# Splitting the per-group embedding quantisation in two on VectorE, and moving the row statistics and the norm factors later in the pipelined turn

A Trainium2 kernel in raw Bass, reviewed for correctness before it was run.

## The reference

~~~python
import numpy as np
import jax
import jax.numpy as jnp
def _softmax(x, axis=-1):
    return jax.nn.softmax(x, axis=axis)
def _gelu(x):
    return jax.nn.gelu(x, approximate=True)
def _silu(x):
    return jax.nn.silu(x)
def _sigmoid(x):
    return jax.nn.sigmoid(x)
def _layernorm(x, axis=-1, eps=1e-05):
    m = jnp.mean(x, axis=axis, keepdims=True)
    v = jnp.var(x, axis=axis, keepdims=True)
    return (x - m) / jnp.sqrt(v + eps)
def _scatter_add(tgt, idx, src, axis=0):
    return tgt.at[idx].add(src)
def _segment_sum(src, seg, n):
    return jax.ops.segment_sum(src, seg, n)
kernel_name = 'mk_lm_tower_d1_tok_ids1024_r4_bd6b4f'
def setup_inputs(seed: int=0):
    np.random.seed(seed)
    _w = jnp.asarray
    def _rec_inputs():
        import jax
        import jax.numpy as jnp
        _rk = jax.random.key(seed)
        x = jax.random.randint(jax.random.fold_in(_rk, 1), (64, 128), 0, 50257, jnp.int32)
        return x
    x = _rec_inputs()
    def _L0_tok_setup():
        import jax, jax.numpy as jnp
        import numpy as np
        TIER_BITS = [16, 8, 6, 4]
        def quantize_ste(x, bits):
            if bits >= 16:
                return x
            max_val = float(2 ** (bits - 1) - 1)
            scale = jnp.maximum(jnp.max(jnp.abs(x)), 1e-08) / max_val
            x_q = jnp.clip(jnp.round(x / scale), -max_val, max_val) * scale
            return x + jax.lax.stop_gradient(x_q - x)
        key = jax.random.key(seed)
        ks = jax.random.split(key, 6)
        dim = 256
        sizes = [64, 512 - 64, 4096 - 512, 50257 - 4096]
        tws = [jax.random.normal(ks[i], (sizes[i], dim), dtype=jnp.float32) * 0.02 for i in range(4)]
        input_ids = jax.random.randint(ks[4], (8, 512), 0, 50257, dtype=jnp.int64)
        return {'input_ids': input_ids, 'tw0': tws[0], 'tw1': tws[1], 'tw2': tws[2], 'tw3': tws[3], 'ts0': jnp.ones((1, dim), jnp.float32) * 0.1, 'ts1': jnp.ones((1, dim), jnp.float32) * 0.1, 'ts2': jnp.ones((1, dim), jnp.float32) * 0.1, 'ts3': jnp.ones((1, dim), jnp.float32) * 0.1}
    _L0_tok_all = _L0_tok_setup()
    _L0_tok_in = {k: v for k, v in _L0_tok_all.items() if k in ('tw0', 'tw1', 'tw2', 'tw3', 'ts0', 'ts1', 'ts2', 'ts3')}
    del _L0_tok_all
    def _L0_attn_setup():
        import jax, jax.numpy as jnp
        import numpy as np
        B_, L_, D_ = (2, 1024, 256)
        E_ = 2
        DIN = E_ * D_
        P_ = 64
        H_ = DIN // P_
        N_ = 16
        K_ = 4
        DPROJ = 2 * DIN + 2 * N_ + H_
        CONVD = DIN + 2 * N_
        def rms(x, w, eps=1e-06):
            return x * jax.lax.rsqrt(jnp.mean(x * x, -1, keepdims=True) + eps) * w
        def mixer(x, in_proj_w, conv_w, conv_b, A_param, dt_bias, D_skip, out_proj_w, out_proj_b):
            b, l, _ = x.shape
            proj = x @ in_proj_w.T
            zgate, u, Bc, Cc, dt = jnp.split(proj, [DIN, 2 * DIN, 2 * DIN + N_, 2 * DIN + 2 * N_], axis=-1)
            xBC = jnp.concatenate([u, Bc, Cc], -1)
            xt = jnp.pad(xBC.transpose(0, 2, 1), ((0, 0), (0, 0), (K_ - 1, 0)))
            conv = jax.lax.conv_general_dilated(xt, conv_w, (1,), 'VALID', feature_group_count=CONVD, dimension_numbers=('NCH', 'OIH', 'NCH'))
            xBC = jax.nn.silu(conv.transpose(0, 2, 1) + conv_b)
            u, Bc, Cc = jnp.split(xBC, [DIN, DIN + N_], axis=-1)
            Bc = Bc * jax.lax.rsqrt(jnp.sum(Bc * Bc, -1, keepdims=True) + 1e-06)
            Cc = Cc * jax.lax.rsqrt(jnp.sum(Cc * Cc, -1, keepdims=True) + 1e-06)
            dt = jax.nn.softplus(dt + dt_bias)
            A = jax.nn.relu(A_param)[None, :, None, :]
            uh = u.reshape(b, l, H_, P_)
            def step(carry, inp):
                z, y = carry
                dt_t, B_t, C_t, u_t = inp
                d = dt_t[:, :, None, None]
                Bu = u_t[..., None] * B_t[:, None, None, :]
                z = (z + d * (Bu - A * y)) / (1.0 + d * d * A)
                y = y + d * z
                out = jnp.einsum('bhpn,bn->bhp', y, C_t)
                return ((z, y), out)
            z0 = jnp.zeros((b, H_, P_, N_), x.dtype)
            seq = (dt.transpose(1, 0, 2), Bc.transpose(1, 0, 2), Cc.transpose(1, 0, 2), uh.transpose(1, 0, 2, 3))
            _, ys = jax.lax.scan(step, (z0, jnp.zeros_like(z0)), seq)
            yout = ys.transpose(1, 0, 2, 3) + D_skip[None, None, :, None] * uh
            yout = yout.reshape(b, l, DIN) * jax.nn.silu(zgate)
            return yout @ out_proj_w.T + out_proj_b
        def block_forward(x, norm1_w, in_proj_w, conv_w, conv_b, A_param, dt_bias, D_skip, out_proj_w, out_proj_b, norm2_w, fc1_w, fc1_b, fc2_w, fc2_b):
            x = x + mixer(rms(x, norm1_w), in_proj_w, conv_w, conv_b, A_param, dt_bias, D_skip, out_proj_w, out_proj_b)
            h = rms(x, norm2_w)
            h = jax.nn.gelu(h @ fc1_w.T + fc1_b, approximate=True)
            return x + h @ fc2_w.T + fc2_b
        key = jax.random.key(seed)
        ks = jax.random.split(key, 16)
        s = lambda i, shape, sc=1.0: jax.random.normal(ks[i], shape, jnp.float32) * sc
        return dict(x=s(0, (B_, L_, D_)), norm1_w=jnp.ones((D_,), jnp.float32), in_proj_w=s(1, (DPROJ, D_), D_ ** (-0.5)), conv_w=s(2, (CONVD, 1, K_), 0.3), conv_b=jnp.zeros((CONVD,), jnp.float32), A_param=jax.random.uniform(ks[3], (H_, N_), jnp.float32), dt_bias=s(4, (H_,), 0.2) - 3.0, D_skip=s(5, (H_,), 0.1) + 1.0, out_proj_w=s(6, (D_, DIN), DIN ** (-0.5)), out_proj_b=jnp.zeros((D_,), jnp.float32), norm2_w=jnp.ones((D_,), jnp.float32), fc1_w=s(7, (4 * D_, D_), D_ ** (-0.5)), fc1_b=jnp.zeros((4 * D_,), jnp.float32), fc2_w=s(8, (D_, 4 * D_), (4 * D_) ** (-0.5)), fc2_b=jnp.zeros((D_,), jnp.float32))
    _L0_attn_all = _L0_attn_setup()
    _L0_attn_in = {k: v for k, v in _L0_attn_all.items() if k in ('norm1_w', 'in_proj_w', 'conv_w', 'conv_b', 'A_param', 'dt_bias', 'D_skip', 'out_proj_w', 'out_proj_b', 'norm2_w', 'fc1_w', 'fc1_b', 'fc2_w', 'fc2_b')}
    del _L0_attn_all
    def _L0_ffn_setup():
        import jax, jax.numpy as jnp
        import numpy as np
        EPS = 1e-05
        key = jax.random.key(seed)
        kx, kw, kb = jax.random.split(key, 3)
        B, S, K, N = (8, 2048, 256, 256)
        x = jax.random.normal(kx, (B, S, K), dtype=jnp.float32)
        W = jax.random.normal(kw, (N, K), dtype=jnp.float32) * 0.02
        weight_scale = jnp.maximum(jnp.max(jnp.abs(W), axis=1, keepdims=True) / 127.0, EPS)
        weight_int8 = jnp.clip(jnp.round(W / weight_scale), -128, 127).astype(jnp.int8)
        bias = jax.random.normal(kb, (N,), dtype=jnp.float32) * 0.01
        return {'x': x, 'weight_int8': weight_int8, 'weight_scale': weight_scale, 'bias': bias}
    _L0_ffn_all = _L0_ffn_setup()
    _L0_ffn_in = {k: v for k, v in _L0_ffn_all.items() if k in ('weight_int8', 'weight_scale', 'bias')}
    del _L0_ffn_all
    return {'x': x, 'L0_tok_tw0': _L0_tok_in['tw0'], 'L0_tok_tw1': _L0_tok_in['tw1'], 'L0_tok_tw2': _L0_tok_in['tw2'], 'L0_tok_tw3': _L0_tok_in['tw3'], 'L0_tok_ts0': _L0_tok_in['ts0'], 'L0_tok_ts1': _L0_tok_in['ts1'], 'L0_tok_ts2': _L0_tok_in['ts2'], 'L0_tok_ts3': _L0_tok_in['ts3'], 'L0_attn_norm1_w': _L0_attn_in['norm1_w'], 'L0_attn_in_proj_w': _L0_attn_in['in_proj_w'], 'L0_attn_conv_w': _L0_attn_in['conv_w'], 'L0_attn_conv_b': _L0_attn_in['conv_b'], 'L0_attn_A_param': _L0_attn_in['A_param'], 'L0_attn_dt_bias': _L0_attn_in['dt_bias'], 'L0_attn_D_skip': _L0_attn_in['D_skip'], 'L0_attn_out_proj_w': _L0_attn_in['out_proj_w'], 'L0_attn_out_proj_b': _L0_attn_in['out_proj_b'], 'L0_attn_norm2_w': _L0_attn_in['norm2_w'], 'L0_attn_fc1_w': _L0_attn_in['fc1_w'], 'L0_attn_fc1_b': _L0_attn_in['fc1_b'], 'L0_attn_fc2_w': _L0_attn_in['fc2_w'], 'L0_attn_fc2_b': _L0_attn_in['fc2_b'], 'L0_ffn_weight_int8': _L0_ffn_in['weight_int8'], 'L0_ffn_weight_scale': _L0_ffn_in['weight_scale'], 'L0_ffn_bias': _L0_ffn_in['bias']}
def reference(x, L0_tok_tw0, L0_tok_tw1, L0_tok_tw2, L0_tok_tw3, L0_tok_ts0, L0_tok_ts1, L0_tok_ts2, L0_tok_ts3, L0_attn_norm1_w, L0_attn_in_proj_w, L0_attn_conv_w, L0_attn_conv_b, L0_attn_A_param, L0_attn_dt_bias, L0_attn_D_skip, L0_attn_out_proj_w, L0_attn_out_proj_b, L0_attn_norm2_w, L0_attn_fc1_w, L0_attn_fc1_b, L0_attn_fc2_w, L0_attn_fc2_b, L0_ffn_weight_int8, L0_ffn_weight_scale, L0_ffn_bias):
    import jax
    import jax.numpy as jnp
    def _L0_tok_ref(input_ids, tw0, tw1, tw2, tw3, ts0, ts1, ts2, ts3):
        import jax, jax.numpy as jnp
        import numpy as np
        TIER_BITS = [16, 8, 6, 4]
        def quantize_ste(x, bits):
            if bits >= 16:
                return x
            max_val = float(2 ** (bits - 1) - 1)
            scale = jnp.maximum(jnp.max(jnp.abs(x)), 1e-08) / max_val
            x_q = jnp.clip(jnp.round(x / scale), -max_val, max_val) * scale
            return x + jax.lax.stop_gradient(x_q - x)
        tws = [tw0, tw1, tw2, tw3]
        tss = [ts0, ts1, ts2, ts3]
        table = jnp.concatenate([quantize_ste(tws[i] * tss[i], TIER_BITS[i]) for i in range(4)], axis=0)
        return jnp.take(table, input_ids, axis=0)
    def _L0_attn_ref(x, norm1_w, in_proj_w, conv_w, conv_b, A_param, dt_bias, D_skip, out_proj_w, out_proj_b, norm2_w, fc1_w, fc1_b, fc2_w, fc2_b):
        import jax, jax.numpy as jnp
        import numpy as np
        B_, L_, D_ = (2, 1024, 256)
        E_ = 2
        DIN = E_ * D_
        P_ = 64
        H_ = DIN // P_
        N_ = 16
        K_ = 4
        DPROJ = 2 * DIN + 2 * N_ + H_
        CONVD = DIN + 2 * N_
        def rms(x, w, eps=1e-06):
            return x * jax.lax.rsqrt(jnp.mean(x * x, -1, keepdims=True) + eps) * w
        def mixer(x, in_proj_w, conv_w, conv_b, A_param, dt_bias, D_skip, out_proj_w, out_proj_b):
            b, l, _ = x.shape
            proj = x @ in_proj_w.T
            zgate, u, Bc, Cc, dt = jnp.split(proj, [DIN, 2 * DIN, 2 * DIN + N_, 2 * DIN + 2 * N_], axis=-1)
            xBC = jnp.concatenate([u, Bc, Cc], -1)
            xt = jnp.pad(xBC.transpose(0, 2, 1), ((0, 0), (0, 0), (K_ - 1, 0)))
            conv = jax.lax.conv_general_dilated(xt, conv_w, (1,), 'VALID', feature_group_count=CONVD, dimension_numbers=('NCH', 'OIH', 'NCH'))
            xBC = jax.nn.silu(conv.transpose(0, 2, 1) + conv_b)
            u, Bc, Cc = jnp.split(xBC, [DIN, DIN + N_], axis=-1)
            Bc = Bc * jax.lax.rsqrt(jnp.sum(Bc * Bc, -1, keepdims=True) + 1e-06)
            Cc = Cc * jax.lax.rsqrt(jnp.sum(Cc * Cc, -1, keepdims=True) + 1e-06)
            dt = jax.nn.softplus(dt + dt_bias)
            A = jax.nn.relu(A_param)[None, :, None, :]
            uh = u.reshape(b, l, H_, P_)
            def step(carry, inp):
                z, y = carry
                dt_t, B_t, C_t, u_t = inp
                d = dt_t[:, :, None, None]
                Bu = u_t[..., None] * B_t[:, None, None, :]
                z = (z + d * (Bu - A * y)) / (1.0 + d * d * A)
                y = y + d * z
                out = jnp.einsum('bhpn,bn->bhp', y, C_t)
                return ((z, y), out)
            z0 = jnp.zeros((b, H_, P_, N_), x.dtype)
            seq = (dt.transpose(1, 0, 2), Bc.transpose(1, 0, 2), Cc.transpose(1, 0, 2), uh.transpose(1, 0, 2, 3))
            _, ys = jax.lax.scan(step, (z0, jnp.zeros_like(z0)), seq)
            yout = ys.transpose(1, 0, 2, 3) + D_skip[None, None, :, None] * uh
            yout = yout.reshape(b, l, DIN) * jax.nn.silu(zgate)
            return yout @ out_proj_w.T + out_proj_b
        def block_forward(x, norm1_w, in_proj_w, conv_w, conv_b, A_param, dt_bias, D_skip, out_proj_w, out_proj_b, norm2_w, fc1_w, fc1_b, fc2_w, fc2_b):
            x = x + mixer(rms(x, norm1_w), in_proj_w, conv_w, conv_b, A_param, dt_bias, D_skip, out_proj_w, out_proj_b)
            h = rms(x, norm2_w)
            h = jax.nn.gelu(h @ fc1_w.T + fc1_b, approximate=True)
            return x + h @ fc2_w.T + fc2_b
        return block_forward(x, norm1_w, in_proj_w, conv_w, conv_b, A_param, dt_bias, D_skip, out_proj_w, out_proj_b, norm2_w, fc1_w, fc1_b, fc2_w, fc2_b)
    def _L0_ffn_ref(x, weight_int8, weight_scale, bias):
        import jax, jax.numpy as jnp
        import numpy as np
        EPS = 1e-05
        B, S, K = x.shape
        x2 = x.reshape(-1, K)
        x_scale = jnp.maximum(jnp.abs(x2).max() / 127.0, EPS)
        x_int8 = jnp.clip(jnp.round(x2 / x_scale), -128, 127).astype(jnp.int8)
        acc_i32 = jax.lax.dot_general(x_int8, weight_int8.T, dimension_numbers=(((1,), (0,)), ((), ())), preferred_element_type=jnp.int32)
        out = acc_i32.astype(jnp.float32) * x_scale * weight_scale.T
        out = out + bias
        return out.reshape(B, S, -1)
    h = _L0_tok_ref(x, L0_tok_tw0, L0_tok_tw1, L0_tok_tw2, L0_tok_tw3, L0_tok_ts0, L0_tok_ts1, L0_tok_ts2, L0_tok_ts3)
    h = h + _L0_attn_ref(_layernorm(h, axis=-1), L0_attn_norm1_w, L0_attn_in_proj_w, L0_attn_conv_w, L0_attn_conv_b, L0_attn_A_param, L0_attn_dt_bias, L0_attn_D_skip, L0_attn_out_proj_w, L0_attn_out_proj_b, L0_attn_norm2_w, L0_attn_fc1_w, L0_attn_fc1_b, L0_attn_fc2_w, L0_attn_fc2_b)
    h = h + _L0_ffn_ref(_layernorm(h, axis=-1), L0_ffn_weight_int8, L0_ffn_weight_scale, L0_ffn_bias)
    return h
_drawn_inputs = setup_inputs
def setup_inputs(seed=0):
    import zlib
    import numpy as np
    out = dict(_drawn_inputs(seed))
    spreads = {'L0_tok_ts0': (0.10000000149011612, 0.6),
     'L0_tok_ts1': (0.10000000149011612, 0.6),
     'L0_tok_ts2': (0.10000000149011612, 0.2),
     'L0_tok_ts3': (0.10000000149011612, 0.2),
     'L0_attn_norm1_w': (1.0, 0.2),
     'L0_attn_conv_b': (0.0, 0.1),
     'L0_attn_out_proj_b': (0.0, 0.1),
     'L0_attn_norm2_w': (1.0, 0.2),
     'L0_attn_fc1_b': (0.0, 0.1),
     'L0_attn_fc2_b': (0.0, 0.1)}
    factors = {'L0_ffn_bias': 5.59}
    for name, (base, spread) in spreads.items():
        noise = np.random.default_rng([zlib.crc32(name.encode()), seed]).standard_normal(out[name].shape)
        drawn = base * np.exp(spread * noise) if base else spread * noise
        out[name] = jnp.asarray(drawn.astype(out[name].dtype))
    for name, factor in factors.items():
        out[name] = (out[name] * factor).astype(out[name].dtype)
    return out
~~~

## The kernel before

This version passed the check below.

Parts that the change does not touch are left out, as marked.

~~~python
from contextlib import ExitStack
import concourse.bass as bass
from concourse import mybir
from concourse.alu_op_type import AluOpType as ALU
ACT = mybir.ActivationFunctionType
AX = mybir.AxisListType
F32 = mybir.dt.float32
BF16 = mybir.dt.bfloat16
I32 = mybir.dt.int32
I8 = mybir.dt.int8
P = 128
SEQS, LEN, D = 64, 128, 256
KD = D // P
G = 4
GROUPS = SEQS // G
TOK = G * LEN
DIN, NST, HEADS, HP = 512, 16, 8, 64
UT = DIN // P
FF = 4 * D
FT = FF // P
SMALL = 2 * NST + HEADS
TAPS = 4
HG = 2
CH = 2
CL = LEN // CH
SC = G * CH
LANES = HG * SC
TIERS = [0, 64, 512, 4096, 50257]
LEVELS = [0.0, 127.0, 31.0, 7.0]
# ... lines 30 to 32 left out
STREAM = 24
TILES3 = ROWS3 // STREAM
RING = 3
GATHERS = 8
MAGIC = 12582912.0
RSQRT_SEED = 1597463007.0
DOWN40, DOWN80 = 2.0 ** -40, 2.0 ** -80
COLUMNS = (("a_eff", HG), ("omega", HG), ("neg_omega", HG), ("inv_a", HG), ("norm1", KD), ("norm2", KD),
           ("bc_tap", TAPS), ("bc_bias", 1), ("dt_bias", 1), ("u_tap", UT * TAPS), ("u_bias", UT), ("d_skip", UT),
           ("fc1_bias", FT), ("part0", 1), ("part1", 1), ("neg_part0", 1), ("eps6", 1), ("inv_levels", 4))
WIDTH = sum(n for _, n in COLUMNS)
# ... lines 44 to 48 left out
def build(nc, a, out):
    with ExitStack() as ctx:
        def sb(name, shape, dt=F32):
            return ctx.enter_context(nc.sbuf_tensor(name, shape, dt))
        def sem(name):
            return ctx.enter_context(nc.semaphore(name))
# ... lines 55 to 65 left out
        norm_sum = sb("norm_sum", [2 * NST, P])
        causal = sb("causal", [P, CH, CL])
        head_blk = sb("head_blk", [P, 4])
        cols = sb("cols", [P, WIDTH])
# ... lines 70 to 84 left out
        bank = [ctx.enter_context(nc.psum_tensor(f"bank{i}", [P, 512], F32)) for i in range(8)]
# ... lines 86 to 103 left out
        with ExitStack() as part:
            def tmp(name, shape, dt=F32):
                return part.enter_context(nc.sbuf_tensor(name, shape, dt))
# ... lines 107 to 132 left out
            QUADS = SEQS // 4
            block = part.enter_context(nc.Block())
            @block.sync
            def _(sp):
# ... lines 137 to 140 left out
                sp.dma_start(ident[:], a["ident"]).then_inc(const_in, 16)
                for n, (src, np_, nr, _) in enumerate(tiles):
                    if n >= RING:
                        sp.wait_ge(tile_read, n - RING + 1)
# ... lines 145 to 194 left out
            def _(dve):
# ... lines 196 to 222 left out
                def scale_tokens(upto):
                    while scaled[0] < upto:
# ... lines 225 to 229 left out
                        scaled[0] += 1
                for n, (_, np_, nr, tier) in enumerate(tiles):
                    dve.wait_ge(rows_in[n % RING], 16 * (n // RING + 1))
                    dve.tensor_reduce(tilemax[0:np_, n % 2, :], ring[n % RING][0:np_, 0:nr, :].rearrange("p r c -> p c r"),
# ... lines 234 to 281 left out
        LEAD = 3
        stage = ctx.enter_context(ExitStack())
        def sb(name, shape, dt=F32):
            return stage.enter_context(nc.sbuf_tensor(name, shape, dt))
# ... lines 286 to 296 left out
        bcd = sb("bcd", [SMALL, TOK])
        X2 = sb("X2", [P, CL, 2, LANES])
        Gs = sb("Gs", [P, CL + 1, 2, LANES])
        stp = sb("stp", [P, 2, LANES])
        rm = sb("rm", [P, CL, LANES])
        d_rep = sb("d_rep", [P, HG, TOK])
        b_rep = sb("b_rep", [P, TOK])
        c_rep = sb("c_rep", [P, TOK])
        bk = sb("bk", [P, CL, LANES])
        ends = sb("ends", [P, 4, SC])
        rm_end = sb("rm_end", [P, SC])
        Kf = sb("Kf", [P, HG * G, 2 * P])
        Qf = sb("Qf", [P, HG, TOK])
        qbd = [sb(f"qbd{i}", [P, CH, 4, CL]) for i in range(2)]
        MT = [sb(f"MT{i}", [P, CH, 4, CL]) for i in range(2)]
        uT = sb("uT", [P, UT, TOK])
# ... lines 313 to 317 left out
        eps5 = sb("eps5", [P, G])
        eps6 = sb("eps6", [P, G])
        st3 = sb("st3", [P, G, 6])
        mv3 = sb("mv3", [P, G, 2])
        mx3 = sb("mx3", [P, G])
        scan_rows = nc.dram_tensor("scan_rows", (SMALL, TOK), F32, kind="Internal").ap()
        begun = sem("begun")
        quant = signal("quant", 5 * G)
        bn = signal("bn", G)
        ln = signal("ln", 6)
        xr_ready = signal("xr_ready", G)
        xr_T = signal("xr_T", KD)
        xT_ready = signal("xT_ready", KD)
        small_mm = signal("small_mm", 1)
        tap0 = signal("tap0", 1)
        dt_in = signal("dt_in", 2)
        cv = signal("cv", TAPS - 1)
        bc_silu = signal("bc_silu", 1)
        bc_sq = signal("bc_sq", 1)
        dt_act = signal("dt_act", 2)
        ss_mm = signal("ss_mm", 1)
        nrm_act = signal("nrm_act", 2)
        nrm_dve = signal("nrm_dve", 3)
        d_ready = signal("d_ready", 1)
        bc_ready = signal("bc_ready", 1)
        d_stored = signal("d_stored", 16)
        bc_stored = signal("bc_stored", 16)
        d_in = signal("d_in", 16 * 4 * HG)
        b_in = signal("b_in", 16 * 2 * 4)
        c_in = signal("c_in", 16 * 2 * 4)
        x_ready = signal("x_ready", 4)
        bk_ready = signal("bk_ready", HG)
        rec = signal("rec", 2 * CL)
        sq_ready = signal("sq_ready", 1)
        kq = signal("kq", 11)
        inverted = signal("inverted", 1)
        k_ready = signal("k_ready", 3)
        q_ready = signal("q_ready", HG)
        u_mm = signal("u_mm", UT)
        u_tap0 = signal("u_tap0", UT)
        u_cv = signal("u_cv", UT * (TAPS - 1))
        u_ready = signal("u_ready", UT)
        z_mm = signal("z_mm", UT)
        z_ready = signal("z_ready", UT)
        u_T = signal("u_T", G)
        utok_ready = signal("utok_ready", G)
        stats_held = signal("stats_held", 2)
        xl_dve = signal("xl_dve", G)
        xl_ready = signal("xl_ready", 1)
        qbd_ready = signal("qbd_ready", 4 * HG * G)
        s_mm = signal("s_mm", HG * G)
        m_ready = signal("m_ready", HG * G)
        y_mm = signal("y_mm", HG * G)
        gate1 = signal("gate1", UT)
        yg_ready = signal("yg_ready", UT)
        o_mm = signal("o_mm", 2)
        x2_ready = signal("x2_ready", 2)
        ssq_ready = signal("ssq_ready", G)
        rsq = signal("rsq", 12)
        xm_ready = signal("xm_ready", G)
        xm_T = signal("xm_T", KD)
        xmT_ready = signal("xmT_ready", KD)
        f1_mm = signal("f1_mm", FT)
        gelu = signal("gelu", FT)
        f2_mm = signal("f2_mm", FT + 1)
        hx = signal("hx", 2)
        h2_ready = signal("h2_ready", 2)
        stats3 = signal("stats3", G)
        bn3 = signal("bn3", G)
        mu3_ready = signal("mu3_ready", 1)
        ln3 = signal("ln3", 2)
        x3 = signal("x3", G)
        mx = signal("mx", 2)
        def since(g, n=1):
            return not isinstance(g, int) or g >= n
        def chunks(ap):
            return ap.rearrange("p (s t) -> p t s", t=CL)
        def dve_quantise(dve, g):
            tk = lambda i, j: tok[:, i, bass.ds(g * G + j, 1)]
            v = lambda j: MT[j // 2][:].rearrange("p c h t -> p (c h t)")[:, (j % 2) * D:(j % 2 + 1) * D]
            if since(g, 3):
                dve.wait_ge(y_mm.sem, y_mm.at(g - 3))
            steps = (
                lambda j: dve.tensor_scalar(v(j), rows(g, j), tk(0, j), MAGIC, ALU.mult, ALU.add),
                lambda j: dve.tensor_scalar(v(j), v(j), tk(2, j), tk(3, j), ALU.min, ALU.max),
                lambda j: dve.tensor_scalar(v(j), v(j), MAGIC, tk(1, j), ALU.subtract, ALU.mult),
                lambda j: dve.tensor_tensor(v(j), v(j), rows(g, j), ALU.subtract),
                lambda j: dve.scalar_tensor_tensor(rows(g, j), v(j), tk(4, j), rows(g, j), ALU.mult, ALU.add))
            for n, step in enumerate(steps):
                for j in range(G):
                    if n and j % 2 == 0:
                        dve.wait_ge(quant.sem, quant.at(g, (n - 1) * G + j + 2))
                    step(j).then_inc(quant.sem, 1)
        def dve_row_stats(dve, g):
            dve.drain()
            for j in range(G):
                dve.bn_stats(st[:, j, :], rows(g, j))
            dve.drain()
            for j in range(G):
                dve.bn_aggr(mv[:, j, :], st[:, j, :]).then_inc(bn.sem, 1)
        def pool_norm_factors(pool, g):
            pool.wait_ge(bn.sem, bn.at(g))
            var = mv[:, :, 1]
            if since(g):
                pool.wait_ge(stats_held.sem, stats_held.at(g - 1))
                pool.wait_ge(xr_ready.sem, xr_ready.at(g - 1))
            pool.tensor_tensor(lnst[:, 0, :], var, eps5[:], ALU.add).then_inc(ln.sem, 1)
            pool.wait_ge(ln.sem, ln.at(g, 1))
            pool.tensor_tensor(lnst[:, 1, :], lnst[:, 0, :], half[:, 0:G], ALU.pow).then_inc(ln.sem, 1)
            pool.wait_ge(ln.sem, ln.at(g, 2))
            pool.tensor_tensor(lnst[:, 2, :], lnst[:, 1, :], lnst[:, 1, :], ALU.mult).then_inc(ln.sem, 1)
            pool.wait_ge(ln.sem, ln.at(g, 3))
            pool.tensor_tensor(lnst[:, 3, :], lnst[:, 2, :], var, ALU.mult).then_inc(ln.sem, 1)
            pool.wait_ge(ln.sem, ln.at(g, 4))
            pool.tensor_tensor(lnst[:, 3, :], lnst[:, 3, :], eps6[:], ALU.add).then_inc(ln.sem, 1)
            pool.wait_ge(ln.sem, ln.at(g, 5))
            pool.tensor_tensor(lnst[:, 4, :], lnst[:, 3, :], half[:, 0:G], ALU.pow).then_inc(ln.sem, 1)
        def dve_rms_rows(dve, g):
            if since(g):
                dve.wait_ge(xr_T.sem, xr_T.at(g - 1))
            if since(g, 3):
                dve.wait_ge(xm_T.sem, xm_T.at(g - 3))
            dve.wait_ge(ln.sem, ln.at(g))
            for j in range(G):
                dve.tensor_scalar(xr[:, j, :], rows(g, j), mv[:, j, 0:1], lnst[:, 1, j:j + 1],
                                  ALU.subtract, ALU.mult).then_inc(x3r.sem, 1)
            for j in range(G):
                dve.wait_ge(x3r.sem, x3r.at(g, j + 1))
                dve.tensor_scalar(xr[:, j, :], xr[:, j, :], lnst[:, 4, j:j + 1], None, ALU.mult) \
                    .then_inc(xr_ready.sem, 1)
        x3r = signal("xr_ln", G)
        def pe_transpose_rows(pe, g):
            pe.wait_ge(xr_ready.sem, xr_ready.at(g))
            if since(g, 2):
                pe.wait_ge(utok_ready.sem, utok_ready.at(g - 2))
            elif since(g):
                pe.wait_ge(bc_ready.sem, bc_ready.at(0))
                pe.wait_ge(d_ready.sem, d_ready.at(0))
            for k in range(KD):
                for j in range(G):
                    last = pe.transpose(tb[k][:, j * LEN:(j + 1) * LEN], xr[:, j, k * P:(k + 1) * P], ident[:])
                last.then_inc(xr_T.sem, 1)
        def act_rows_T(act, g):
            if since(g):
                act.wait_ge(z_mm.sem, z_mm.at(g - 1))
            for k in range(KD):
                act.wait_ge(xr_T.sem, xr_T.at(g, k + 1))
                act.activation(xT[:, k, :], tb[k][:, :], ACT.Copy).then_inc(xT_ready.sem, 1)
        def project(pe, dst, c0, c1, done):
            for k in range(KD):
                last = pe.matmul(dst, w_in[:, k, c0:c1], xT[:, k, :], start=(k == 0), stop=(k == KD - 1))
            last.then_inc(done, 1)
        def pe_small(pe, g):
            pe.wait_ge(xT_ready.sem, xT_ready.at(g))
            project(pe, tb[0][0:SMALL, :], 2 * DIN, 2 * DIN + SMALL, small_mm.sem)
        BC = slice(0, 2 * NST)
        DT = slice(2 * NST, SMALL)
        def act_small_in(act, g):
            ps = tb[0]
            act.wait_ge(small_mm.sem, small_mm.at(g))
            act.activation(bc[BC, :], ps[BC, :], ACT.Identity, bias=c("bc_bias", 0, BC), scale=c("bc_tap", TAPS - 1, BC)) \
                .then_inc(tap0.sem, 1)
            act.activation(bc[DT, :], ps[DT, :], ACT.Identity, bias=c("dt_bias", 0, DT)).then_inc(dt_in.sem, 1)
            act.activation(bsq[DT, :], ps[DT, :], ACT.Abs, bias=c("dt_bias", 0, DT)).then_inc(dt_in.sem, 1)
        def act_small_silu(act, g):
            act.wait_ge(cv.sem, cv.at(g))
            act.activation(bc[BC, :], bc[BC, :], ACT.Silu).then_inc(bc_silu.sem, 1)
            act.wait_ge(bc_silu.sem, bc_silu.at(g))
            act.activation(bsq[BC, :], bc[BC, :], ACT.Square).then_inc(bc_sq.sem, 1)
            act.wait_ge(dt_in.sem, dt_in.at(g))
# ... lines 488 to 558 left out
        def dve_bk(dve, g, hg):
# ... lines 560 to 565 left out
            dve.scalar_tensor_tensor(bk[:, :, s], X2[:, :, 0, s], c("inv_a", hg), chunks(b_rep[:]),
                                     ALU.mult, ALU.mult).then_inc(bk_ready.sem, 1)
        def pool_recurrence(pool, g, steps):
            if steps[0] == 0:
                pool.wait_ge(x_ready.sem, x_ready.at(g))
                if since(g):
                    pool.wait_ge(kq.sem, kq.at(g - 1))
                    pool.wait_ge(k_ready.sem, k_ready.at(g - 1))
            for t in steps:
                if t:
                    pool.wait_ge(rec.sem, rec.at(g, 2 * t))
                pool.tensor_tensor(stp[:], Gs[:, t, ::-1, :], X2[:, t, :, :], ALU.mult).then_inc(rec.sem, 1)
                pool.wait_ge(rec.sem, rec.at(g, 2 * t + 1))
                pool.tensor_tensor(Gs[:, t + 1, :, :], Gs[:, t, :, :], stp[:], ALU.add).then_inc(rec.sem, 1)
        def act_squares(act, g):
            act.wait_ge(rec.sem, rec.at(g))
            act.wait_ge(bk_ready.sem, bk_ready.at(g))
            act.activation(X2[:, :, :, :], Gs[:, 1:, :, :], ACT.Square, scale=DOWN40).then_inc(sq_ready.sem, 1)
        def first(ap):
            return ap.rearrange("p t (s c) -> p c s t", c=CH)[:, 0]
        def second(ap):
            return ap.rearrange("p t (s c) -> p c s t", c=CH)[:, 1]
        def dve_keys(dve, g):
            dve.wait_ge(sq_ready.sem, sq_ready.at(g))
            dve.tensor_tensor(rm[:], X2[:, :, 0, :], X2[:, :, 1, :], ALU.add).then_inc(kq.sem, 1)
            if since(g):
                dve.wait_ge(s_mm.sem, s_mm.at(g - 1))
            dve.tensor_tensor(Kf[:, :, 0:CL], first(bk[:]), first(Gs[:, 0:CL, 1, :]), ALU.mult).then_inc(k_ready.sem, 1)
            dve.tensor_tensor(Kf[:, :, P + CL:2 * P], second(bk[:]), second(Gs[:, 0:CL, 1, :]), ALU.mult) \
                .then_inc(k_ready.sem, 1)
            lane0 = lambda ap: ap.rearrange("p (s c) -> p c s", c=CH)[:, 0]
            dve.wait_ge(kq.sem, kq.at(g, 1))
            dve.reciprocal(rm_end[:], lane0(rm[:, CL - 1, :])).then_inc(kq.sem, 1)
            dve.wait_ge(kq.sem, kq.at(g, 2))
            dve.scalar_tensor_tensor(ends[:, 0, :], lane0(Gs[:, CL, 1, :]), DOWN80, rm_end[:],
                                     ALU.mult, ALU.mult).then_inc(kq.sem, 1)
            dve.scalar_tensor_tensor(ends[:, 1, :], lane0(Gs[:, CL, 0, :]), DOWN80, rm_end[:],
                                     ALU.mult, ALU.mult).then_inc(kq.sem, 1)
            dve.wait_ge(c_in.sem, c_in.at(g))
            if since(g):
                dve.wait_ge(qbd_ready.sem, qbd_ready.at(g - 1))
            for hg in range(HG):
                dve.tensor_tensor(Qf[:, hg, :].rearrange("p (s t) -> p s t", t=CL),
                                  Gs[:, 1:, 0, hg * SC:(hg + 1) * SC].rearrange("p t s -> p s t"),
                                  c_rep[:].rearrange("p (s t) -> p s t", t=CL), ALU.mult).then_inc(kq.sem, 1)
            dve.wait_ge(kq.sem, kq.at(g, 4))
            dve.tensor_scalar(ends[:, 2, :], ends[:, 1, :], c("part0"), None, ALU.mult)
# ... lines 613 to 617 left out
            dve.wait_ge(kq.sem, kq.at(g, 8))
            t1 = X2[:].rearrange("p t a l -> p (t a l)")[:, 0:2 * SC * CL].rearrange("p (a s t) -> p a s t", a=2, s=SC)
            bcast = lambda i: ends[:, i, :].unsqueeze(2).to_broadcast([P, SC, CL])
            dve.tensor_tensor(t1[:, 0], first(Gs[:, 0:CL, 1, :]), bcast(2), ALU.mult).then_inc(kq.sem, 1)
            dve.tensor_tensor(t1[:, 1], first(Gs[:, 0:CL, 0, :]), bcast(3), ALU.mult).then_inc(kq.sem, 1)
            dve.wait_ge(kq.sem, kq.at(g, 10))
            dve.tensor_tensor(t1[:, 0], t1[:, 0], t1[:, 1], ALU.add).then_inc(kq.sem, 1)
            dve.wait_ge(kq.sem, kq.at(g, 11))
            dve.tensor_tensor(Kf[:, :, P:P + CL], first(bk[:]), t1[:, 0], ALU.mult).then_inc(k_ready.sem, 1)
        def dve_inverse(dve, g):
            dve.reciprocal(rm[:], rm[:]).then_inc(inverted.sem, 1)
        def dve_queries(dve, g):
            dve.wait_ge(inverted.sem, inverted.at(g))
            for hg in range(HG):
                q = Qf[:, hg, :].rearrange("p (s t) -> p s t", t=CL)
                dve.scalar_tensor_tensor(q, rm[:, :, hg * SC:(hg + 1) * SC].rearrange("p t s -> p s t"), DOWN80, q,
                                         ALU.mult, ALU.mult).then_inc(q_ready.sem, 1)
# ... lines 635 to 669 left out
        def act_silu_z(act, g, tiles):
            if tiles[0] == 0 and since(g):
                act.wait_ge(o_mm.sem, o_mm.at(g - 1))
            for f in tiles:
# ... lines 674 to 706 left out
        def pool_out_bias(pool, g):
            pool.wait_ge(xl_dve.sem, xl_dve.at(g))
            pool.tensor_tensor(xl[:], xl[:], out_b[:].unsqueeze(1).to_broadcast([P, G, D]), ALU.add) \
                .then_inc(xl_ready.sem, 1)
        def act_q_blocks(act, g, which):
            if which[0] == 0:
                act.wait_ge(q_ready.sem, q_ready.at(g))
                if since(g):
                    act.wait_ge(s_mm.sem, s_mm.at(g - 1))
            for i in which:
                hg, j = divmod(i, G)
                if i >= 2:
# ... lines 719 to 724 left out
        def pe_scores(pe, g, i):
# ... lines 726 to 732 left out
            for ch in range(CH):
                last = pe.matmul(sbk[i % 2][:, ch * 4 * CL:(ch + 1) * 4 * CL], Kf[:, hg * G + j, ch * P:(ch + 1) * P],
                                 qbd[i % 2][:, ch, :, :], start=True, stop=True)
            last.then_inc(s_mm.sem, 1)
        def dve_mask(dve, g, i):
# ... lines 738 to 742 left out
            dve.tensor_tensor(MT[i % 2][:], sbk[i % 2][:, :].rearrange("p (c h t) -> p c h t", c=CH, h=4),
                              causal[:].unsqueeze(2).to_broadcast([P, CH, 4, CL]), ALU.mult).then_inc(m_ready.sem, 1)
        def pe_scan_out(pe, g, i):
            hg, j = divmod(i, G)
# ... lines 747 to 781 left out
        def act_sum_squares(act, g, n):
            if n == 0 and since(g):
                act.wait_ge(f2_mm.sem, f2_mm.at(g - 1))
            act.wait_ge(x2_ready.sem, x2_ready.at(g, n + 1))
# ... lines 786 to 830 left out
                    pe.wait_ge(z_ready.sem, z_ready.at(scanned, n + 1))
            else:
                pe.wait_ge(gelu.sem, gelu.at(g, n - 3))
            for k in range(KD):
                last = pe.matmul(pj[n % 4][:, :], w_fc1[:, k, n * P:(n + 1) * P], mT[:, k, :],
                                 start=(k == 0), stop=(k == KD - 1))
            last.then_inc(f1_mm.sem, 1)
        def act_gelu(act, g, n):
            act.wait_ge(f1_mm.sem, f1_mm.at(g, n + 1))
            if n >= LEAD:
                act.wait_ge(f2_mm.sem, f2_mm.at(g, n - LEAD + 1))
            elif since(g):
                act.wait_ge(f2_mm.sem, f2_mm.at(g - 1))
            act.activation(gl[n % LEAD][:], pj[n % 4][:, :], ACT.Gelu_apprx_tanh, bias=c("fc1_bias", n)) \
                .then_inc(gelu.sem, 1)
        def pe_fc2(pe, g, n):
            if n == 0:
                pe.wait_ge(x2_ready.sem, x2_ready.at(g))
            pe.wait_ge(gelu.sem, gelu.at(g, n + 1))
            for j in range(G):
                last = pe.matmul(sbk[j // 2][:, (j % 2) * D:(j % 2 + 1) * D], gl[n % LEAD][:, j * LEN:(j + 1) * LEN],
                                 w_fc2[:, n, :], start=(n == 0 and j % 2 == 0), stop=(n == FT - 1),
                                 skip_group_check=True)
                if n == FT - 1 and j == 1:
                    last.then_inc(f2_mm.sem, 1)
            last.then_inc(f2_mm.sem, 1)
        def pool_residual(pool, g):
            pool.wait_ge(x2_ready.sem, x2_ready.at(g))
            pool.tensor_tensor(rows(g, 0, G), rows(g, 0, G), xl[:].rearrange("p j c -> p (j c)"), ALU.add) \
                .then_inc(hx.sem, 1)
            pool.drain()
            pool.tensor_tensor(rows(g, 0, G).rearrange("p (j c) -> p j c", j=G),
                               rows(g, 0, G).rearrange("p (j c) -> p j c", j=G),
                               fc2_b[:].unsqueeze(1).to_broadcast([P, G, D]), ALU.add).then_inc(hx.sem, 1)
        def dve_h2(dve, g):
            dve.wait_ge(hx.sem, hx.at(g))
            for n in range(2):
                dve.wait_ge(f2_mm.sem, f2_mm.at(g, FT + n))
                dve.tensor_tensor(rows(g, 2 * n, 2), sbk[n][:, :], rows(g, 2 * n, 2), ALU.add) \
                    .then_inc(h2_ready.sem, 1)
        def dve_stats3(dve, g, j):
            if j == 0:
                dve.drain()
            dve.bn_stats(st3[:, j, :], rows(g, j)).then_inc(stats3.sem, 1)
        def dve_mean3(dve, g):
            dve.drain()
            for j in range(G):
                dve.bn_aggr(mv3[:, j, :], st3[:, j, :]).then_inc(bn3.sem, 1)
            dve.wait_ge(bn3.sem, bn3.at(g))
            dve.tensor_copy(mu3[:, bass.ds(g * G, G)], mv3[:, :, 0]).then_inc(mu3_ready.sem, 1)
        def pool_rstd3(pool, g):
            pool.wait_ge(bn3.sem, bn3.at(g))
            if since(g):
                pool.wait_ge(ln3.sem, ln3.at(g - 1))
            pool.tensor_tensor(lnst[:, 5, :], mv3[:, :, 1], eps5[:], ALU.add).then_inc(ln3.sem, 1)
            pool.wait_ge(ln3.sem, ln3.at(g, 1))
            pool.tensor_tensor(rs3[:, bass.ds(g * G, G)], lnst[:, 5, :], half[:, 0:G], ALU.pow).then_inc(ln3.sem, 1)
        def dve_max3(dve, g, staged):
            dve.wait_ge(q_ready.sem, q_ready.at(staged))
            dve.wait_ge(ln3.sem, ln3.at(g))
            dve.wait_ge(mu3_ready.sem, mu3_ready.at(g))
            tmp3 = rm[:].rearrange("p t l -> p (t l)").rearrange("p (j c) -> p j c", j=G)
            for j in range(G):
                dve.tensor_scalar(tmp3[:, j, :], rows(g, j), mu3[:, bass.ds(g * G + j, 1)],
                                  rs3[:, bass.ds(g * G + j, 1)], ALU.subtract, ALU.mult).then_inc(x3.sem, 1)
            dve.wait_ge(x3.sem, x3.at(g))
            dve.tensor_reduce(mx3[:], tmp3, AX.X, ALU.max, apply_absolute_value=True).then_inc(mx.sem, 1)
            dve.wait_ge(mx.sem, mx.at(g, 1))
            dve.tensor_tensor(gmax[:], gmax[:], mx3[:], ALU.max).then_inc(mx.sem, 1)
        def turns(eng, turn):
            turn(0, True, False, False, True)
            turn(1, True, True, False, True)
            with eng.Fori(2, GROUPS - 1) as g:
                turn(g, True, True, True, True)
            turn(GROUPS - 1, True, True, True, False)
            turn(GROUPS, False, True, True, False)
            turn(GROUPS + 1, False, False, True, False)
        def pe_turn(pe):
            def turn(g, first, second, third, nxt):
                p, m = g - 1, g - 2
                for f in range(UT):
                    if first and f == 2:
                        pe_transpose_rows(pe, g)
                    if second:
                        pe_z(pe, p, f)
                if third:
                    pe_mlp_T(pe, m)
                if first:
                    pe_small(pe, g)
                for n in range(FT + LEAD):
                    if third and n < FT:
                        pe_fc1(pe, m, n, p if second else None)
                    if second and n == FT + 1:
                        pe_u_T(pe, p, g if first else None, 0)
                        pe_u_T(pe, p, g if first else None, 1)
                    if third and n >= LEAD:
                        pe_fc2(pe, m, n - LEAD)
                    if first and n == 4:
                        pe_ss(pe, g)
                if second:
                    pe_u_T(pe, p, g if first else None, 2)
                    pe_u_T(pe, p, g if first else None, 3)
                    for i in range(HG * G):
                        pe_scores(pe, p, i)
                        if i:
                            pe_scan_out(pe, p, i - 1)
                    pe_scan_out(pe, p, HG * G - 1)
                if first:
                    pe_u(pe, g)
                if second:
                    pe_out(pe, p)
            turns(pe, turn)
        def act_turn(act):
            def turn(g, first, second, third, nxt):
                p, m = g - 1, g - 2
                if second:
                    act_silu_z(act, p, (0, 1))
                if third:
                    act_rms_rows(act, m, g if first else None)
                if second:
                    act_silu_z(act, p, (2,))
                if first:
                    act_rows_T(act, g)
                if second:
                    act_silu_z(act, p, (3,))
                if third:
                    act_mlp_T(act, m)
                if first:
                    act_small_in(act, g)
                for n in range(FT):
                    if third:
                        act_gelu(act, m, n)
                    if second and n == 0:
                        act_squares(act, p)
                    if first and n == 1:
                        act_small_silu(act, g)
                    if first and n == 3:
                        act_small_norm(act, g)
                    if first and n == 6:
                        act_rep(act, g)
                if second:
                    act_q_blocks(act, p, range(2))
                    act_utok(act, p)
                    act_q_blocks(act, p, range(2, HG * G))
                if first:
                    act_u_tap0(act, g)
                if first:
                    act_silu_u(act, g, (0, 1))
                if second:
                    act_sum_squares(act, p, 0)
                if first:
                    act_silu_u(act, g, (2,))
                if second:
                    act_sum_squares(act, p, 1)
                if first:
                    act_silu_u(act, g, (3,))
            turns(act, turn)
        def dve_turn(dve):
            def turn(g, first, second, third, nxt):
                p, m = g - 1, g - 2
                if nxt:
                    dve_quantise(dve, g + 1)
                if first:
                    dve_conv_small(dve, g)
                if second:
                    dve_keys(dve, p)
                if first:
                    dve_d(dve, g)
                if second:
                    dve_layer_norm(dve, p)
                if first:
                    dve_hold_stats(dve, g)
                if nxt:
                    dve_row_stats(dve, g + 1)
                if second:
                    dve_inverse(dve, p)
                if first:
                    dve_bc(dve, g)
                if second:
                    dve_queries(dve, p)
                if third:
                    dve_h2(dve, m)
                for i in range(HG * G):
                    if second:
                        dve_mask(dve, p, i)
                    if third and i < G:
                        dve_stats3(dve, m, i)
                    if first and i in (G, G + 1):
                        dve_bk(dve, g, i - G)
                    if third and i == G + 2:
                        dve_mean3(dve, m)
                if second:
                    dve_gate(dve, p)
                if first:
                    dve_conv_u(dve, g, (0, 1))
                if nxt:
                    dve_rms_rows(dve, g + 1)
                if second:
                    dve_x2(dve, p, 0)
                if first:
                    dve_conv_u(dve, g, (2,))
                if second:
                    dve_x2(dve, p, 1)
                if first:
                    dve_conv_u(dve, g, (3,))
                if second:
                    dve_rms(dve, p)
                if third:
                    dve_max3(dve, m, p if second else GROUPS - 1)
            dve_quantise(dve, 0)
            dve_row_stats(dve, 0)
            dve_rms_rows(dve, 0)
            turns(dve, turn)
        def pool_turn(pool):
            def turn(g, first, second, third, nxt):
                p, m = g - 1, g - 2
                if third:
                    pool_residual(pool, m)
                if second:
                    pool_out_bias(pool, p)
                if nxt:
                    pool_norm_factors(pool, g + 1)
                if first:
                    pool_recurrence(pool, g, range(0, CL // 2))
                if third:
                    pool_rstd3(pool, m)
                if first:
                    pool_recurrence(pool, g, range(CL // 2, CL))
            pool_norm_factors(pool, 0)
            turns(pool, turn)
        with nc.Block() as block:
            @block.sync
            def _(sp):
                def turn(g, first, second, third, nxt):
                    if first:
                        sp_replicate(sp, g)
                turns(sp, turn)
            @block.tensor
            def _(pe):
                pe_turn(pe)
            @block.scalar
            def _(act):
                act_turn(act)
            @block.vector
            def _(dve):
                dve.tensor_copy(Gs[:, 0, 0, :], c("part0").to_broadcast([P, LANES]))
                dve.tensor_copy(Gs[:, 0, 1, :], c("part1").to_broadcast([P, LANES]))
                dve.memset(Kf[:], 0.0)
                dve.memset(qbd[0][:], 0.0)
                dve.memset(qbd[1][:], 0.0)
                dve.memset(eps5[:], 1e-5)
                dve.memset(eps6[:], 1e-6)
                dve.memset(half[:], -0.5).then_inc(begun, 1)
                dve_turn(dve)
            @block.gpsimd
            def _(pool):
                pool.wait_ge(begun, 1)
                pool_turn(pool)
        stage.close()
        with ExitStack() as part:
            def tmp(name, shape, dt=F32):
                return part.enter_context(nc.sbuf_tensor(name, shape, dt))
            f32q = [tmp(f"f32q{i}", [P, G, D]) for i in range(2)]
            whole = [tmp(f"whole{i}", [P, G, D], BF16) for i in range(2)]
            wholeT = [tmp(f"wholeT{i}", [P, KD, TOK], BF16) for i in range(2)]
            accT = [tmp(f"accT{i}", [P, KD, TOK]) for i in range(2)]
            res = [tmp(f"res{i}", [P, G, D]) for i in range(2)]
            rs_q = tmp("rs_q", [P, SEQS])
            xmax = tmp("xmax", [P, 8])
            q_cols = tmp("q_cols", [P, 2, KD])
            shift = tmp("shift", [P, 2])
            q_cols_in = sem("q_cols_in")
            gm_max, gm_T, xs_step = sem("gm_max"), sem("gm_T"), sem("xs_step")
            rq = signal("rq", G)
            rounded = signal("rounded", 2)
            whole_ready = signal("whole_ready", 1)
            whole_T = signal("whole_T", 1)
            wT_ready = signal("wT_ready", 1)
            acc_mm = signal("acc_mm", KD)
            accT_ready = signal("accT_ready", KD)
            out_T = signal("out_T", 2)
            res_ready = signal("res_ready", 2)
            stored = [signal(f"stored{i}", 16) for i in range(2)]
            out_v = out.rearrange("b t c -> t b c")
            block = part.enter_context(nc.Block())
            def twice(eng, body):
                body(0, 0, 0)
                body(1, 1, 0)
                with eng.Fori(1, GROUPS // 2) as i:
                    body(i * 2, 0, i)
                    body(i * 2 + 1, 1, i)
            def later(i):
                return not isinstance(i, int) or i > 0
            @block.sync
            def _(sp):
                def store(g, b, i):
                    sp.wait_ge(res_ready.sem, res_ready.at(g))
                    sp.dma_start(out_v[:, bass.ds(g * G, G), :], res[b][:]).then_inc(stored[b].sem, 16)
                sp.dma_start(q_cols[:], a["q_cols"]).then_inc(q_cols_in, 16)
                twice(sp, store)
                for b in range(2):
# ... lines 1132 to 1254 left out
def kernel(x, L0_tok_tw0, L0_tok_tw1, L0_tok_tw2, L0_tok_tw3, L0_tok_ts0, L0_tok_ts1, L0_tok_ts2, L0_tok_ts3,
# ... lines 1256 to 1273 left out
    A = f["L0_attn_A_param"]
# ... lines 1275 to 1291 left out
    cols["inv_levels"][:, 1:4] = np.float32(1.0) / np.array(LEVELS[1:4], np.float32)
    s, t = np.arange(P)[:, None, None], np.arange(LEN).reshape(1, CH, CL)
    ids = x.astype(np.int32) if x.dtype != np.int32 else x
    ts = np.concatenate([f[f"L0_tok_ts{i}"] for i in range(4)])
# ... lines 1296 to 1315 left out
    a = {k: nc.dram_tensor(f"in_{k}", v.shape, mybir.dt.from_np(v.dtype), kind="ExternalInput").ap()
         for k, v in arrays.items()}
    out = nc.dram_tensor("out", (SEQS, LEN, D), F32, kind="ExternalOutput").ap()
# ... lines 1319 to 1322 left out
~~~

## The change

The change shortens VectorE's path to the keys and to the Pool recurrence. Only the first three quantisation steps of group g+1 stay at the head of the turn; the last two follow the query scaling, and the row statistics move into the mask loop. Pool now runs the first half of the recurrence before the norm factors of the next group, so it does not wait on those statistics. The constants `QA`, `RS` and `SQ` hold the placements so that they can be tuned.

~~~diff
--- before.py
+++ after.py
@@ -391,24 +391,24 @@
         def since(g, n=1):
             return not isinstance(g, int) or g >= n
         def chunks(ap):
             return ap.rearrange("p (s t) -> p t s", t=CL)
-        def dve_quantise(dve, g):
+        def dve_quantise(dve, g, which=range(5)):
             tk = lambda i, j: tok[:, i, bass.ds(g * G + j, 1)]
             v = lambda j: MT[j // 2][:].rearrange("p c h t -> p (c h t)")[:, (j % 2) * D:(j % 2 + 1) * D]
-            if since(g, 3):
+            if which[0] == 0 and since(g, 3):
                 dve.wait_ge(y_mm.sem, y_mm.at(g - 3))
             steps = (
                 lambda j: dve.tensor_scalar(v(j), rows(g, j), tk(0, j), MAGIC, ALU.mult, ALU.add),
                 lambda j: dve.tensor_scalar(v(j), v(j), tk(2, j), tk(3, j), ALU.min, ALU.max),
                 lambda j: dve.tensor_scalar(v(j), v(j), MAGIC, tk(1, j), ALU.subtract, ALU.mult),
                 lambda j: dve.tensor_tensor(v(j), v(j), rows(g, j), ALU.subtract),
                 lambda j: dve.scalar_tensor_tensor(rows(g, j), v(j), tk(4, j), rows(g, j), ALU.mult, ALU.add))
-            for n, step in enumerate(steps):
+            for n in which:
                 for j in range(G):
                     if n and j % 2 == 0:
                         dve.wait_ge(quant.sem, quant.at(g, (n - 1) * G + j + 2))
-                    step(j).then_inc(quant.sem, 1)
+                    steps[n](j).then_inc(quant.sem, 1)
         def dve_row_stats(dve, g):
             dve.drain()
             for j in range(G):
                 dve.bn_stats(st[:, j, :], rows(g, j))
@@ -904,8 +904,9 @@
                 turn(g, True, True, True, True)
             turn(GROUPS - 1, True, True, True, False)
             turn(GROUPS, False, True, True, False)
             turn(GROUPS + 1, False, False, True, False)
+        QA, RS, SQ = 3, 2, 0
         def pe_turn(pe):
             def turn(g, first, second, third, nxt):
                 p, m = g - 1, g - 2
                 for f in range(UT):
@@ -954,14 +955,16 @@
                 if second:
                     act_silu_z(act, p, (3,))
                 if third:
                     act_mlp_T(act, m)
+                if second and SQ < 0:
+                    act_squares(act, p)
                 if first:
                     act_small_in(act, g)
                 for n in range(FT):
                     if third:
                         act_gelu(act, m, n)
-                    if second and n == 0:
+                    if second and n == SQ:
                         act_squares(act, p)
                     if first and n == 1:
                         act_small_silu(act, g)
                     if first and n == 3:
@@ -988,9 +991,9 @@
         def dve_turn(dve):
             def turn(g, first, second, third, nxt):
                 p, m = g - 1, g - 2
                 if nxt:
-                    dve_quantise(dve, g + 1)
+                    dve_quantise(dve, g + 1, range(0, QA))
                 if first:
                     dve_conv_small(dve, g)
                 if second:
                     dve_keys(dve, p)
@@ -999,23 +1002,25 @@
                 if second:
                     dve_layer_norm(dve, p)
                 if first:
                     dve_hold_stats(dve, g)
+                if second:
+                    dve_inverse(dve, p)
+                if first:
+                    dve_bc(dve, g)
+                if second:
+                    dve_queries(dve, p)
                 if nxt:
-                    dve_row_stats(dve, g + 1)
-                if second:
-                    dve_inverse(dve, p)
-                if first:
-                    dve_bc(dve, g)
-                if second:
-                    dve_queries(dve, p)
+                    dve_quantise(dve, g + 1, range(QA, 5))
                 if third:
                     dve_h2(dve, m)
                 for i in range(HG * G):
                     if second:
                         dve_mask(dve, p, i)
                     if third and i < G:
                         dve_stats3(dve, m, i)
+                    if nxt and i == RS:
+                        dve_row_stats(dve, g + 1)
                     if first and i in (G, G + 1):
                         dve_bk(dve, g, i - G)
                     if third and i == G + 2:
                         dve_mean3(dve, m)
@@ -1047,12 +1052,12 @@
                 if third:
                     pool_residual(pool, m)
                 if second:
                     pool_out_bias(pool, p)
+                if first:
+                    pool_recurrence(pool, g, range(0, CL // 2))
                 if nxt:
                     pool_norm_factors(pool, g + 1)
-                if first:
-                    pool_recurrence(pool, g, range(0, CL // 2))
                 if third:
                     pool_rstd3(pool, m)
                 if first:
                     pool_recurrence(pool, g, range(CL // 2, CL))
~~~

## The check

The check is the build for the chip, then a run in the instruction-level simulator with its race detector on. The run must end, and the outputs must be finite and agree with the reference within bounds. The ways it can end:

A. it passes
B. a data race: two accesses to the same memory (SBUF, PSUM or DRAM) that nothing orders, a PSUM bank conflict among them
C. a semaphore race: a wait that different increments can meet, or an increment or clear that is not ordered with a wait and can change what the wait sees
D. deadlock or hang: instructions wait on each other for ever, whether the build finds the cycle, the simulator stops, or the run times out
E. NaN or inf turns up in an output or on the way
F. wrong values: finite, but they differ from the reference by more than the check allows
G. a read of memory that was never written or still holds another tile's data, or an access out of bounds
H. the build refuses the kernel: no space, an operand or instruction that the hardware rules do not allow, or a check of the builder such as low-precision accumulation
I. the chip stops the program with an error

## The review, before the run

**Quantisation split.** `which` is `range(0, 3)`, then `range(3, 5)`, so each group still makes 5·G = 20 increments of `quant` in the old order. Step 3 waits for 2·4+2 = 10 and 12; step 4 waits for 14 and 16. All of these are made earlier on the same queue. `which[0] == 0` keeps the `y_mm` wait on the half that first writes `MT`. The prologue call uses the default `range(5)`. The arithmetic is unchanged.

**`MT` as scratch over a longer window.** `v(0)` and `v(1)` fill `MT[0]`; `v(2)` and `v(3)` fill `MT[1]`. They must now survive `dve_conv_small`, `dve_keys`, `dve_d`, `dve_layer_norm`, `dve_hold_stats`, `dve_inverse`, `dve_bc` and `dve_queries`. The visible bodies use `rm`, `X2`, `Kf`, `Qf` and `ends`. The signal counts of the hidden ones suggest direct writes (`xl_dve` is G per group). PE reads `MT` only after `m_ready`, which comes after the second half.

**`MT` handed to the masks (least trust).** Step 4 reads `v(j)`, and `dve_mask(p, 0)` then overwrites `MT[0]`. The drain in `dve_row_stats` used to stand between them; it now comes after mask 2. The write-after-write is closed, because step 4 waits for step 3. What remains is a write after a read on one in-order engine.

From turn 2 on, `dve_h2` follows step 4 and reads `sbk`. `pe_scores` must not overwrite `sbk` before that read, so `s_mm` should carry the order back to the mask; that wait is in hidden lines. In turn 1 `third` is false, so only VectorE queue order separates step 4 from masks 0 and 1. The values are safe, since a later VectorE instruction does not write before an earlier one has read. A detector that wants a semaphore even for this case would report it. Elsewhere the kernel does guard such cases, as with `q_ready` in `dve_max3`.

**Row statistics.** `dve_row_stats` starts with `dve.drain()`, so step 4's writes to `rows(g+1)` land before `bn_stats` reads them. That drain also covers `hold_stats(g)` reading `mv`. In turn 0 the loop still reaches `i == RS` without masks, so `bn` is incremented once per row in every `nxt` turn. `dve_rms_rows` waits on `ln`, which follows `bn`.

**Hazards the old drain covered.** `dve_inverse` needs `rm`, which `kq` covers inside `dve_keys`. `dve_queries` needs `Qf` (`kq` 5 and 6), covered by the waits for 8 and 11, and `rm`, covered by `inverted`. `dve_bk` runs at i = 4 and 5, after the new drain at i = 2. Quantisation of group 2 has no `y_mm` wait, but turn 0's drain already finished group 1's reads of `MT`.

**Pool reorder.** The first recurrence half waits for `x_ready(g)`, `kq(g-1)` and `k_ready(g-1)`, which order its writes to `Gs` and `stp` by themselves. `pool_norm_factors(g+1)` keeps its waits on `bn`, `stats_held` and `xr_ready`. The `ln` counts do not change.

**Deadlock.** `bn(g+1)` now needs masks 0 to 2, hence PE scores and ACT query blocks of group p. Those need recurrence results of p from the previous turn and nothing from Pool's norm factors in this turn. `x_ready(g)` is produced before the masks. `rms_rows(g+1)` needs `ln(g+1)`, which Pool reaches after 32 recurrence steps that wait on nothing later. `mean3` at i = 6 precedes `rms_rows`, so `rstd3` is reached as well. No cycle appears.

**Build and knobs.** There is no new allocation or operand shape. With `SQ = 0` the squares stay where they were, and the `SQ < 0` branch is never taken.

Chances: A 60%, B 29%, C 1%, D 4%, E 1%, F 3%, G 1%, H 1%, I 0%.

Forecast: A

## The result

The version failed with a data race.

~~~text
RaceCondition: Single-core race (core 0)
WRITE(MT0) without proper synchronization with prior op READ(MT0) which is DVE instruction #299, but this WRITE is only synchronized with DVE instructions through #298.
Prior Instruction I-3123 : DVE TensorScalarPtr wait:S[quant]>=54 out=[dt.float32@h_set+2048:[[16384, 128], [1, 256]]] in=[dt.float32@MT0_set:[[512, 128], [1, 256]], dt.float32@tok_set+264:[[320, 128], [1, 1]], dt.float32@h_set+2048:[[16384, 128], [1, 256]]] op0=AluOpType.mult reverse0=False op1=AluOpType.add reverse1=False apply_transpose=False is_tensor_scalar_addr=False is_scalar_tensor_tensor=True is_tensor_tensor_scan=False negate_second_output=False  update:S[quant]++1
Current Instruction I-3129 : DVE TensorTensor wait:S[s_mm]>=1 out=[dt.float32@MT0_set:[[512, 128], [1, 512]]] in=[dt.float32@bank2_set:[[512, 128], [1, 512]], dt.float32@causal_set:[[128, 128], [64, 2], [0, 4], [1, 64]]] op=AluOpType.mult  update:S[m_ready]++1
~~~

## The repair

A later version passed the same check. Against the failing version:

~~~diff
--- before.py
+++ after.py
@@ -1007,18 +1007,20 @@
                     dve_inverse(dve, p)
                 if first:
                     dve_bc(dve, g)
                 if second:
                     dve_queries(dve, p)
                 if nxt:
                     dve_quantise(dve, g + 1, range(QA, 5))
                 if third:
                     dve_h2(dve, m)
+                if second and nxt:
+                    dve.wait_ge(quant.sem, quant.at(g + 1))
                 for i in range(HG * G):
                     if second:
                         dve_mask(dve, p, i)
                     if third and i < G:
                         dve_stats3(dve, m, i)
                     if nxt and i == RS:
                         dve_row_stats(dve, g + 1)
                     if first and i in (G, G + 1):
                         dve_bk(dve, g, i - G)
~~~

## Why

**The fault.** Two moves together removed, in turn 1 at least, what had ordered the last quantisation step before the masks. `dve_quantise(dve, g + 1, range(QA, 5))` now stands after `dve_queries`. `dve_row_stats`, with its leading `dve.drain()`, now runs inside the mask loop under `if nxt and i == RS`, after mask 2.

Step 4 reads `v(j)`. `v(0)` and `v(1)` are the two halves of `MT[0]`; `v(2)` and `v(3)` are those of `MT[1]`. `dve_mask` writes `MT[i % 2]`, so mask 0 overwrites the bytes step 4 has just read.

**The numbers.** Each group makes 5·G = 20 increments of `quant`. The prior instruction waits for `S[quant]>=54`. That is 2·20 + 14, the wait of step 4 at j = 0 in group 2. Its operands agree: `h_set+2048` is 2·G·D, and `tok_set+264` is 4·64 + 8, which is `tk(4, 0)`.

Group 2 is quantised in turn 1, where p = 0. The current instruction waits for `S[s_mm]>=1`, the first score of group 0, so it is mask 0 of that same turn. In turn 1 `third` is false, so `dve_h2` emits nothing between them.

**Why the wait that is there does not cover it.** The last `quant` wait VectorE made is step 4's at j = 2, for 2·20 + 16 = 56. That proves step 3 complete, but not step 4. "Through #298" fits this if #298 is the last step-3 instruction, just before #299.

`s_mm` adds nothing later. The visible VectorE work behind the score is `dve_queries`, which reaches it through `q_ready` and `act_q_blocks`; this precedes steps 3 and 4. The detector does not take VectorE's program order as ordering, so the read at #299 and the mask's write are unordered.

**Why the old version passed.** All five steps stood at the head of the turn. The drain in `dve_row_stats`, and waits such as `kq.at(g, 11)` on later VectorE instructions, came after step 4 and before mask 0.

**The repair.** Its two added lines do all the work: `if second and nxt:` and `dve.wait_ge(quant.sem, quant.at(g + 1))`. In turn 1 the wait is for 2·20 + 20 = 60, which the last step-4 instruction increments. All four reads are then complete before mask 0, so both `MT[0]` and `MT[1]` are safe to overwrite. The value is reached by VectorE's own earlier instructions, so the wait cannot block for ever.

The guard fits every turn that has both the late half and masks. Turn 0 has no masks, and the turns without `nxt` quantise nothing. This is a real ordering on completion, not a relaxation of the check. The repaired version, which passed, keeps the change's placements `QA`, `RS` and `SQ` and its Pool reorder, so none of them needed undoing.

**Not settled.** The detector stopped at the first report. The same missing order between step 4 at j = 2, 3 and mask 1 (`MT[1]`) appears to follow from the printed code, though the starts of `pe_scores` and `dve_mask` are left out, and it was not reported. From turn 2 on, `dve_h2` may carry an order through `sbk` and `s_mm`; the start of `pe_scores` is left out, so the text does not decide whether those turns raced too. Moving the row statistics, with their drain, ahead of the mask loop should also order the two (not run).

## On a chip

Probably only the checker objects, though no chip run is shown. The Trainium skill's PSUM page calls the VectorE queue strict FIFO, and the stale reads that its VectorE page measures between consecutive instructions are ones where an instruction reads what the one before it wrote. Here a later instruction overwrites what earlier ones read, with the j = 2 and j = 3 steps between the last `MT[0]` read and the mask; no shown page measures that case.

## The review in hindsight

The review found the fault and chose the other letter. It named step 4 against mask 0, saw that the drain "now comes after mask 2", and singled out turn 1, where `dve_h2` is absent and "only VectorE queue order separates step 4 from masks 0 and 1". This agrees with the message, which reports mask 0 alone.

The step that went wrong is the weight given to "The values are safe, since a later VectorE instruction does not write before an earlier one has read". That sentence, which the run does not contradict, speaks to values, whereas the check also runs a race detector. That queue order would satisfy the detector was left as an open possibility and then weighted towards passing.

The review's own evidence pointed the other way. `dve_max3` waits on `q_ready`, incremented by VectorE itself, before overwriting `rm`, which `dve_queries` reads. That is the same kind of hazard, guarded by a semaphore. Counting the last `quant` wait, 56 of 60, would have shown that no `quant` wait before mask 0 covers step 4.

## What to carry to other kernels

When a VectorE phase or a drain is moved, list every hazard the old drain closed, including a later write over a buffer that an earlier instruction on the same engine reads. For each, go through the waits between the two accesses and check whether any of them can be met only after the earlier access has completed, comparing its count with the increment made by the earlier instruction. In this run the race detector did not accept VectorE's queue order as ordering; a wait for the last reader's own increment satisfied it.
